# A change to a kernel

A Trainium2 kernel in raw Bass. Each change is traced through the code before it is run; then its result is given, and at the end why.

## The inputs

From the reference program:

~~~python
kernel_name = 'mk_macaron_d1_jaxref_r4_d1dc18'
~~~

The reference program's inputs, by name, type and shape:

~~~text
L0_attn_x: float32 [16, 512, 256]
L0_attn_Wq: float32 [256, 256]
L0_attn_bq: float32 [256]
L0_attn_Wk: float32 [256, 256]
L0_attn_bk: float32 [256]
L0_attn_Wv: float32 [256, 256]
L0_attn_bv: float32 [256]
L0_attn_Wo: float32 [256, 256]
L0_attn_bo: float32 [256]
L0_ffn_sim_matrix: float32 [256, 16]
L0_ffn_gates: float32 [16]
L0_ffn_q_proj: float32 [16, 256, 64]
L0_ffn_k_proj: float32 [16, 256, 64]
L0_ffn_v_proj: float32 [16, 256, 64]
L0_ffn_o_proj: float32 [16, 64, 256]
~~~

## The kernel

This version passes the check below. Parts that the changes do not touch are left out, as marked.

~~~python
from contextlib import ExitStack
import concourse.bass as bass
from concourse import mybir
F32 = mybir.dt.float32
BF16 = mybir.dt.bfloat16
ALU = mybir.AluOpType
ACT = mybir.ActivationFunctionType
ds = bass.ds
P = 128
NB, T, D = 16, 512, 256
KC = D // P
TPB = T // P
TILES = NB * TPB
H, HD = 16, D // 16
HG = 4
GROUPS = H // HG
E, ED = 16, 64
QKV = 3 * ED
TOPK = 31
ROUNDS = (TOPK + 7) // 8
LAST = TOPK - 8 * (ROUNDS - 1) - 1
TH = 8 * (ROUNDS - 1) + LAST
PASSES = 2 * ROUNDS - 1
GANG = 8
LIGHT = (1, 3, 5,)
FOUND = 8 * (ROUNDS - 1)
ORDER = [(p, i, k) for p in range(GANG // 2) for k in range(PASSES) for i in range(2) if k < PASSES - 2 or 2 * p + i not in LIGHT]
STEEP = 2.0 ** 80
LOWER = 2.0 ** 40
STEEPER = 2.0 ** 110
MASKED = -1.0e30
BIG = 3.0e38
CTXW = HG * (HD + 1)
SPAN = 64
UNITS, PAIRS, QUADS = SPAN, SPAN // 2, SPAN // 4
TILE = SPAN // TPB
RING = 16
HALF = RING // 2
RINGX = 7
FIRST, LOOP, FINAL = -2, (2, 13), 17
TURN = 2
SC, EV, TOP, OUTS, GAP, TR, PTE, PV, CT, CTT, CTX = 2, 3, 4, 10, 11, 16, 17, 18, 19, 20, 21
LOW, LCOPY, LTOP, LPICK, LTH = 6, 6, 8, 9, 10
AT = {
    "a": {k: v - 2 * TILE for k, v in {
        "ctx_rec": 69, "ctx_norm": 71, "ctxT": 72, "x": 74, "x_mean": 75, "x_sq": 76, "x_rstd": 77, "h": 78,
        "hT": 79, "h_rinv": 79, "lg": 81, "shift": 82, "top": 83, "pair": 84, "repl": 85, "gate": 87,
        "gate_exp": 88, "gate_em": 89, "gate_sum": 90, "rw": 91, "rwT": 92, "rw_st": 93, "hs": 96, "qkv": 104,
        "qkT": 105, "sc": 107, "sc_max": 107, "sc_nmax": 109, "sc_exp": 110, "sc_rec": 111, "sc_norm": 112,
        "pT": 114, "rb2": 110, "attT": 116, "mix": 117, "y": 119, "out": 120,
    }.items()},
    "b": {k: v - SPAN for k, v in {
        "x_ld": -51, "x_sum": -48, "x_mean": -47, "x_sq": -46, "x_rstd": -45, "h": -44, "hT": -43, "h_rinv": -43,
        "lg": -41, "shift": -40, "top": -39, "pair": -38, "repl": -37, "gate": -34, "gate_exp": -33,
        "gate_em": -32, "gate_sum": -31, "rw": -30, "rwT": -29, "rw_st": -28, "hs": -24, "qkv": -16, "qkT": -15,
        "sc": -14, "sc_max": -13, "sc_nmax": -11, "sc_exp": -10, "sc_rec": -9, "sc_norm": -8, "pT": -6,
        "rb2": -10, "attT": -4, "mix": -3, "y": 0, "y_mean": 2, "y_sq": 3, "y_rstd": 4, "y_norm": 5, "xn": 8,
    }.items()},
}
PROJ = {"Q0": 57 - SPAN, "K0": 59 - SPAN, "V0": 61 - SPAN, "V1": 62 - SPAN, "Q1": 68 - SPAN, "K1": 70 - SPAN}
VMOVE = 7
FILLS = {
    "a": {k: (AT["a"][k], TILE, TILES) for k in ("ctxT", "x", "hT", "lg", "rwT", "qkT", "sc", "pT", "attT", "y")},
    "b": {k: (AT["b"][k], TILE, TILES) for k in ("hT", "lg", "rwT", "qkT", "sc", "pT", "attT", "y", "xn")}
    | {k: (s, SPAN, NB) for k, s in PROJ.items()},
}
CHUNKS = {(n, c): (AT[n]["hs"] + 2 * c, TILE, TILES) for n in "ab" for c in range(4)}
GROUPED = {n: (AT[n]["qkv"], TILE, TILES) for n in "ab"}
MIXES = {n: (AT[n]["mix"], TILE, TILES) for n in "ab"}
class Window:
    def __init__(self, v, lo, hi, turn=1, ahead=0):
        self.v, self.lo, self.hi, self.turn, self.ahead = v, lo, hi, turn, ahead
    def count(self, k, c):
        return self.v * (self.turn * k) + (self.ahead * k + c) if k else c
def due(w, j, slot, period, total):
    if (j - slot) % period:
        return None
    k, c = SPAN // period, (j - slot) // period
    lo, hi = k * w.lo + c, k * w.hi + c
    if hi < 0 or lo >= total:
        return None
    assert 0 <= lo and hi < total
    return w.count(k, c), c
SOON = {"SC": {0: -4, 1: 1, 2: 7, 3: 10}, "EV": {0: -3, 1: 2, 2: 8, 3: 11},
        "TOP": {0: -3, 1: -2, 2: 2, 3: 4, 4: 8, 5: 10, 6: 13, 7: 15}}
def soon(w, j, key, slot, period, total):
    k = SPAN // period
    if w.lo == w.hi:
        for n, at in SOON[key].items():
            if w.lo * SPAN + j == at:
                return n, n - k * w.lo
    at = due(w, j, slot, period, total)
    return None if at and w.lo == w.hi and at[0] in SOON[key] else at
def earlier(w, j, events):
    k_all = c_all = 0
    for slot, period, total in events:
        k, c = SPAN // period, -((slot - j) // period)
        lo, hi = k * w.lo + c, k * w.hi + c
        if hi <= 0:
            continue
        if lo >= total:
            c_all += total
        elif w.lo == w.hi:
            c_all += min(max(lo, 0), total)
        else:
            assert 0 <= lo and hi <= total
            k_all, c_all = k_all + k, c_all + c
    return w.count(k_all, c_all)
def passed(w, c, k):
    p, i = c % GANG // 2, c % 2
    return w.count(SPAN // GANG * len(ORDER), c // GANG * len(ORDER) + ORDER.index((p, i, k)) + 1)
def light(w, j, slot):
    for k, u in enumerate(LIGHT):
        if at := due(w, j, slot + u // 2 * 2, GANG, SPAN // GANG * NB):
            n, c = at
            return n * len(LIGHT) + k, c * len(LIGHT) + k, GANG * c + u
    return None
def fill(n, w, j):
    return earlier(w, j, FILLS[n].values())
def build(nc, x, wqk, bqk, wv, bv, wo, bo, sim, gates, wf, wof, out):
    with ExitStack() as ctx:
        def sb(name, *shape, dtype=F32):
            return ctx.enter_context(nc.sbuf_tensor(name, list(shape), dtype))
        def bank(name):
            return ctx.enter_context(nc.psum_tensor(name, [P, 512], F32))
        def sem(name):
            return ctx.enter_context(nc.semaphore(name))
# ... lines 128 to 150 left out
        QT = sb("QT", P, 2, 2, T)
        KT = sb("KT", P, 2, T)
        V = sb("V", P, TPB, H, 2 * HD)
        Vst = sb("Vst", P, TPB, D)
        S = sb("S", P, RING, T)
        W = sb("W", P, 2, T)
        M8 = sb("M8", P, RING, 8 * ROUNDS)
        OUT = sb("OUT", P, HALF, T, dtype=BF16)
        LM = sb("LM", P, 2, T, dtype=BF16)
        XL = sb("XL", P, 2, T)
# ... lines 161 to 173 left out
        ctxT = sb("ctxT", P, KC, P)
        x1r = sb("x1r", P, RINGX * D)
        RB = sb("RB", P, 2, 4, P)
        HS = sb("HS", P, 2, 4, KC, P)
# ... lines 178 to 180 left out
        xn = sb("xn", P, D)
        smy, mny, vsy, vey, rstdy, nmry = (sb(n, P, 1) for n in ("smy", "mny", "vsy", "vey", "rstdy", "nmry"))
        class Job:
            def __init__(self, n):
                self.n = n
                self.at = AT[n]
                self.x = sb(f"x_{n}", P, TPB, D)
                self.h = sb(f"h_{n}", P, D)
                self.junk = sb(f"junk_{n}", P, D)
                self.hT = sb(f"hT_{n}", P, 2, KC * P)
                self.Lr, self.L, self.R, self.fb, self.fb2, self.pos, self.mk, self.RL, self.eg, self.em, self.rw = (
                    sb(f"{k}_{n}", P, E) for k in ("Lr", "L", "R", "fb", "fb2", "pos", "mk", "RL", "eg", "em", "rw"))
                self.v8 = sb(f"v8_{n}", P, 8)
                self.mr8 = sb(f"mr8_{n}", P, 8)
                (self.sm, self.mn, self.vs, self.ve, self.rstd, self.nmr, self.ss, self.sg, self.rinv, self.na,
                 self.nv, self.gs, self.rgs, self.mxr, self.nm, self.rs, self.rrs) = (
                    sb(f"{k}_{n}", P, 1) for k in ("sm", "mn", "vs", "ve", "rstd", "nmr", "ss", "sg", "rinv", "na",
                                                   "nv", "gs", "rgs", "mxr", "nm", "rs", "rrs"))
                self.rwT = sb(f"rwT_{n}", E, P)
                self.qk = sb(f"qk_{n}", P, 2 * ED)
                self.v = sb(f"v_{n}", P, TPB, 2, ED)
                self.qT = sb(f"qT_{n}", ED, P)
                self.kT = sb(f"kT_{n}", ED, T)
                self.Sr = sb(f"Sr_{n}", P, T)
                self.PTf = sb(f"PTf_{n}", P, T)
                self.attT = sb(f"attT_{n}", P, P)
                self.rows = nc.dram_tensor(f"rows_{n}", (2, E, P), F32, kind="Internal").ap()
                self.F = bank(f"pF{n}")
                self.sem = {k: sem(f"{k}_{n}") for k in (
                    "full", "read", "x_in", "x_sum", "x_mean", "x_sq", "x_eps", "x_rstd", "x_bias", "h_norm", "h_sq",
                    "h_guard", "h_rinv", "shift", "top", "pair", "repl", "gate", "gate_exp", "gate_em", "gate_sum",
                    "gate_rec", "rw", "rw_st", "sc_max", "sc_nmax", "sc_exp", "sc_rec", "sc_norm")}
# ... lines 213 to 221 left out
        LD_ATT = 5 * GROUPS + 4
# ... lines 223 to 234 left out
        s_hs, s_qk, s_qr, s_rb2, s_mix, s_yd = (sem(n) for n in ("s_hs", "s_qk", "s_qr", "s_rb2", "s_mix", "s_yd"))
        block = ctx.enter_context(nc.Block())
        def wait(eng, s, v):
            if not isinstance(v, int) or v > 0:
                eng.wait_ge(s, v)
        def held(eng, s, v):
            wait(eng, s, v)
            eng.sem_inc(s_passed[eng.engine], 1)
        def emit(eng, slot):
            for i in range(FIRST, LOOP[0]):
                for j in range(SPAN):
                    slot(Window(i, i, i), j)
            with eng.Fori(LOOP[0] // TURN, (LOOP[1] + 1) // TURN) as i:
                for a in range(TURN):
                    for j in range(SPAN):
                        slot(Window(i, LOOP[0] + a, LOOP[1] + 1 - TURN + a, TURN, a), j)
            for i in range(LOOP[1] + 1, FINAL + 1):
                for j in range(SPAN):
                    slot(Window(i, i, i), j)
        def tile(J, key, w, j, ahead=0):
            return due(w, j + ahead, J.at[key], TILE, TILES) if key in J.at else None
        def chunk_no(w, j):
            return earlier(w, j, CHUNKS.values())
        def at_proj(key, w, j):
            return due(w, j, PROJ[key], SPAN, NB)
        def at_end(J, key, t):
            if not isinstance(t, int) or key in ("x_rstd", "h_rinv", "y_rstd"):
                return False
            if J.n == "b":
                return t < TPB
            return t >= TILES - (3 if key in ("hs", "sc_nmax", "sc_rec", "mix") else 2)
        def power(eng, ns, src, v1, v2, op1, op2, guarded, out, exponent, guard_ready, out_ready, t):
            ops = (op1,) if op2 is None else (op1, op2)
            ns.tensor_scalar(guarded[:], src[:], v1, v2, *ops).then_inc(guard_ready, 1)
            eng.wait_ge(guard_ready, t + 1)
            ns.tensor_tensor(out[:], guarded[:], exponent[:, 0:1], ALU.pow).then_inc(out_ready, 1)
        def inverse(ends, out, of):
            if ends:
                return nc.vector.reciprocal(out[:], of[:])
            return nc.gpsimd.tensor_tensor(out[:], of[:], minus_one[:, 0:1], ALU.pow)
        def layer(eng, ns, J, w, j, ends):
            q = J.sem
            def mine(key, ahead=0):
                at = tile(J, key, w, j, ahead)
                return at if at and at_end(J, key, at[0]) == ends else None
            if at := mine("ctx_norm"):
                t, c = at
                eng.wait_ge(q["ctx_rec"], t + 1)
                src = ctxr[:, c % 2, :, :].rearrange("p g (h e) -> p g h e", h=HG)
                ns.tensor_tensor(ctxn[:], src[:, :, :, 0:HD],
                                        crec[:].unsqueeze(3).broadcast_to([P, GROUPS, HG, HD]), ALU.mult
                                        ).then_inc(q["ctx_norm"], 1)
            if at := mine("x_mean"):
                t, c = at
                if J.n == "b":
                    held(eng, q["x_sum"], t + 1)
                else:
                    held(eng, q["read"], fill("a", w, j + J.at["x"] - J.at["x_mean"]) + 1)
                ns.tensor_scalar(J.mn[:], J.sm[:], -1.0 / D, None, ALU.mult).then_inc(q["x_mean"], 1)
            if at := mine("x_rstd"):
                t, c = at
                held(eng, q["x_sq"], t + 1)
                power(eng, ns, J.vs, 1.0 / D, 1e-5, ALU.mult, ALU.add, J.ve, J.rstd, minus_half, q["x_eps"], q["x_rstd"], t)
                held(eng, q["x_rstd"], t + 1)
                ns.tensor_scalar(J.nmr[:], J.mn[:], J.rstd[:], None, ALU.mult).then_inc(q["x_bias"], 1)
            if at := mine("h_rinv"):
                t, c = at
                held(eng, q["h_sq"], t + 1)
                power(eng, ns, J.ss, 1e-24, None, ALU.max, None, J.sg, J.rinv, minus_half, q["h_guard"], q["h_rinv"], t)
            if at := mine("shift"):
                t, c = at
                eng.wait_ge(q["read"], fill(J.n, w, j + J.at["lg"] - J.at["shift"]) + 1)
                ns.tensor_tensor(J.L[:], J.Lr[:], sig[:], ALU.subtract).then_inc(q["shift"], 1)
            if at := mine("pair"):
                t, c = at
                held(eng, q["top"], t + 1)
                ns.tensor_copy(J.mr8[:, 0:2], J.v8[:, 0:2]).then_inc(q["pair"], 1)
            if at := mine("gate"):
                t, c = at
                g = q["gate"]
                if ends:
                    wait(eng, g, 7 * t)
                eng.wait_ge(q["repl"], t + 1)
                ns.tensor_tensor(J.fb[:], J.R[:], J.L[:], ALU.subtract).then_inc(g, 1)
                ns.tensor_scalar(J.na[:], J.v8[:, 0:1], 0.0, None, ALU.is_le).then_inc(g, 1)
                ns.tensor_scalar(J.pos[:], J.L[:], 0.0, None, ALU.is_gt).then_inc(g, 1)
                ns.tensor_scalar(J.RL[:], J.L[:], 0.0, None, ALU.max).then_inc(g, 1)
                ns.tensor_scalar(J.nv[:], J.v8[:, 0:1], 0.0, -1.0, ALU.max, ALU.mult).then_inc(g, 1)
                held(eng, g, 7 * t + 5)
# ... lines 324 to 326 left out
            if at := mine("gate_em"):
                t, c = at
                eng.wait_ge(q["gate_exp"], t + 1)
                ns.tensor_tensor(J.em[:], J.eg[:], J.mk[:], ALU.mult).then_inc(q["gate_em"], 1)
            if at := mine("rw"):
                t, c = at
                held(eng, q["gate_sum"], t + 1)
                inverse(ends, J.rgs, J.gs).then_inc(q["gate_rec"], 1)
                held(eng, q["gate_rec"], t + 1)
                ns.tensor_scalar(J.rw[:], J.em[:], J.rgs[:], None, ALU.mult).then_inc(q["rw"], 1)
            for k in range(4):
                if at := mine("hs", -2 * k):
                    t, c = at
                    m = chunk_no(w, j)
                    chunks = [ev for key, ev in CHUNKS.items() if key[1] % 2 == k % 2]
                    eng.wait_ge(s_rb[k % 2], 16 * earlier(w, j, chunks) + 16)
                    wait(eng, s_qk, m - 1)
                    if ends or isinstance(m, int) and m == 4 * TPB:
                        wait(eng, s_hs, m)
                    ns.tensor_tensor(
                        HS[:, k % 2, :, :, :],
                        J.hT[:, c % 2, :].rearrange("p (k t) -> p k t", k=KC).unsqueeze(1).broadcast_to([P, 4, KC, P]),
                        RB[:, k % 2, :, :].unsqueeze(2).broadcast_to([P, 4, KC, P]), ALU.mult).then_inc(s_hs, 1)
            if at := mine("sc_nmax"):
                t, c = at
                held(eng, q["sc_max"], t + 1)
                ns.tensor_scalar(J.nm[:], J.mxr[:], -ED ** -0.5, None, ALU.mult).then_inc(q["sc_nmax"], 1)
            if at := mine("sc_rec"):
                t, c = at
                held(eng, q["sc_exp"], t + 1)
                inverse(ends, J.rrs, J.rs).then_inc(q["sc_rec"], 1)
            if at := mine("mix"):
                t, c = at
                n = earlier(w, j, MIXES.values())
                eng.wait_ge(q["read"], fill(J.n, w, j + J.at["attT"] - J.at["mix"]) + 1)
                eng.wait_ge(s_rb2, 32 * n + 32)
                wait(eng, s_yd, n)
                ns.tensor_tensor(mixT[:], J.attT[:].unsqueeze(1).broadcast_to([P, 8, P]), RB2[:], ALU.mult
                                        ).then_inc(s_mix, 1)
            if at := mine("y_mean"):
                t, c = at
                held(eng, q["read"], fill("b", w, j + J.at["y"] - J.at["y_mean"]) + 1)
                ns.tensor_scalar(mny[:], smy[:], -1.0 / D, None, ALU.mult).then_inc(q["y_mean"], 1)
            if at := mine("y_rstd"):
                t, c = at
                held(eng, q["y_sq"], t + 1)
                power(eng, ns, vsy, 1.0 / D, 1e-5, ALU.mult, ALU.add, vey, rstdy, minus_half, q["y_eps"], q["y_rstd"], t)
                held(eng, q["y_rstd"], t + 1)
                ns.tensor_scalar(nmry[:], mny[:], rstdy[:], None, ALU.mult).then_inc(q["y_bias"], 1)
        x_t = x.rearrange("b (n p) d -> (b n) p d", p=P)
        out_t = out.rearrange("b (n p) d -> (b n) p d", p=P)
        @block.sync
        def _(sp):
# ... lines 380 to 406 left out
            def ffn(J, w, j):
# ... lines 408 to 413 left out
                        sp.dma_start(J.x[:, c % TPB, :], x_t[ds(t, 1)].rearrange("a p d -> (a p) d")).then_inc(q["x_in"], 16)
                if at := tile(J, "rw_st", w, j):
                    t, c = at
                    held(sp, q["read"], fill(J.n, w, j + J.at["rwT"] - J.at["rw_st"]) + 1)
                    if not (isinstance(t, int) and t < 2):
                        held(sp, s_mix, earlier(w, j + J.at["mix"] - J.at["rw_st"] - 2 * TILE, MIXES.values()) + 1)
                    sp.dma_start(J.rows[c % 2], J.rwT[:]).then_inc(q["rw_st"], 16)
                for k in range(4):
                    if at := tile(J, "hs", w, j, 3 - 2 * k):
                        t, c = at
                        held(sp, q["rw_st"], 16 * t + 16)
                        held(sp, s_hs, chunk_no(w, j + 3) - 1)
# ... lines 426 to 430 left out
                if at := tile(J, "rb2", w, j):
                    t, c = at
                    held(sp, q["rw_st"], 16 * t + 16)
                    held(sp, s_mix, earlier(w, j, MIXES.values()))
                    pairs = J.rows[c % 2].rearrange("(c o) t -> o c t", o=2)
                    for o in range(2):
                        sp.dma_start(RB2[o * ED:(o + 1) * ED, :, :], pairs[o].partition_broadcast(ED)
                                     ).then_inc(s_rb2, 16)
                if at := tile(J, "out", w, j):
                    t, c = at
                    held(sp, q["read"], fill("a", w, j + J.at["y"] - J.at["out"]) + 1)
                    sp.dma_start(out_t[ds(t, 1)].rearrange("a p d -> (a p) d"), y[:]).then_inc(q["out_st"], 16)
            def slot(w, j):
                for n in "ab":
                    ffn(jobs[n], w, j)
            emit(sp, slot)
            sp.wait_ge(jobs["a"].sem["out_st"], 16 * TILES)
        @block.tensor
        def _(pe):
# ... lines 450 to 458 left out
            def turn_bias():
                pe.wait_ge(s_ld_wo, 64)
                for c in range(KC):
                    nc.tensor.matmul(pO[0:1, 0:D], bv_col[:, c:c + 1], wo_sb[:, c, :], start=c == 0, stop=False)
                nc.tensor.matmul(pO[0:1, 0:D], ones[0:1, 0:1], bo_row[:, 0, :], start=False, stop=True).then_inc(s_bop, 1)
            def ffn(J, w, j):
                q, F = J.sem, J.F
                n = fill(J.n, w, j)
                if at := tile(J, "ctxT", w, j):
# ... lines 468 to 484 left out
                if at := tile(J, "hT", w, j):
# ... lines 486 to 491 left out
                if at := tile(J, "lg", w, j):
# ... lines 493 to 498 left out
                if at := tile(J, "rwT", w, j):
                    t, c = at
                    wait(pe, q["read"], n)
                    pe.wait_ge(q["rw"], t + 1)
                    nc.tensor.transpose(F[0:E, 0:P], J.rw[:], ident[:]).then_inc(q["full"], 1)
                if at := tile(J, "qkT", w, j):
                    t, c = at
                    wait(pe, q["read"], n)
                    held(pe, s_qr, earlier(w, j, GROUPED.values()))
                    for k in range(2):
                        mm = nc.tensor.transpose(F[0:ED, k * P:(k + 1) * P], J.qk[:, k * ED:(k + 1) * ED], ident[:])
                    mm.then_inc(q["full"], 1)
                if at := tile(J, "sc", w, j):
# ... lines 512 to 517 left out
                if at := tile(J, "pT", w, j):
                    t, c = at
                    wait(pe, q["read"], n)
                    pe.wait_ge(q["sc_norm"], t + 1)
                    for k in range(c % TPB + 1):
                        mm = nc.tensor.transpose(F[:, k * P:(k + 1) * P], J.Sr[:, k * P:(k + 1) * P], ident[:])
                    mm.then_inc(q["full"], 1)
                if at := tile(J, "attT", w, j):
# ... lines 526 to 531 left out
                if at := tile(J, "y", w, j, 1):
                    t, c = at
                    if isinstance(t, int) and (J.n, t) == ("b", 0):
                        pe.wait_ge(s_half, 1)
                    wait(pe, q["read"], fill(J.n, w, j + 1))
                    pe.wait_ge(s_mix, earlier(w, j + 1, MIXES.values()))
                    for k in range(4):
                        nc.tensor.matmul(F[:, 0:D], mixT[:, k, :], wof_sb[:, k, :], start=k == 0, stop=False)
                if at := tile(J, "y", w, j):
# ... lines 541 to 546 left out
                if at := tile(J, "xn", w, j):
# ... lines 548 to 553 left out
            def project(w, j):
                q, F = jobs["b"].sem, jobs["b"].F
                for c in range(2):
                    for i, key in enumerate((f"Q{c}", f"K{c}")):
                        if not at_proj(key, w, j):
                            continue
                        wait(pe, q["read"], fill("b", w, j))
                        for k in range(KC):
                            mm = nc.tensor.matmul(F[:], wqk_sb[:, i * KC + k, c * P:(c + 1) * P], xnT[:, k, :],
                                                  start=k == 0, stop=k == KC - 1)
                        mm.then_inc(q["full"], 1)
                    if at_proj(f"V{c}", w, j):
                        wait(pe, q["read"], fill("b", w, j))
                        for m in range(2):
                            for k in range(KC):
# ... lines 569 to 572 left out
            def scores(n, c):
                m, g = c % QUADS // GROUPS, c % GROUPS
                for h in range(HG):
                    r = 32 * h
                    nc.tensor.matmul(pST[h][:], QT[r:r + 32, g // 2, g % 2, m * P:(m + 1) * P], KT[r:r + 32, g // 2, :],
                                     start=True, stop=True).then_inc(s_sc, 1)
            def group(J, w, j):
                for k in range(4):
                    if at := tile(J, "hs", w, j, -1 - 2 * k):
                        t, c = at
                        if k == 0:
                            wait(pe, s_qr, earlier(w, j, GROUPED.values()))
                        if isinstance(t, int) and (J.n, t) == ("b", 0):
                            pe.wait_ge(s_ld_wf[k], 16)
                        pe.wait_ge(s_hs, chunk_no(w, j))
                        for e in range(4):
                            for i in range(KC):
                                at = (4 * k + e) * QKV
                                mm = nc.tensor.matmul(pQ[:, 0:QKV], HS[:, k % 2, e, i, :], wf_sb[:, i, at:at + QKV],
                                                      start=k + e + i == 0, stop=(k, e, i) == (3, 3, 1))
                        mm.then_inc(s_qk, 1)
            def slot(w, j):
                for n in "ab":
                    ffn(jobs[n], w, j)
                if (w.lo, j) == (-1, 0):
                    turn_bias()
                    pe.wait_ge(s_ld_att, 16 * LD_ATT)
                project(w, j)
                if at := due(w, j, TR, 4, QUADS * NB):
                    n, c = at
                    pe.wait_ge(s_ev, w.count(SPAN, 4 * (c + 4)) if w.lo != w.hi else min(4 * (n + 4), UNITS * NB))
                    for h in range(HG):
                        pe.wait_ge(s_gap, w.count(SPAN, 4 * c + h + 1))
                        r = (4 * c + h) % RING
                        for k in range(TPB):
                            keys = slice(k * P, (k + 1) * P)
                            nc.tensor.matmul(pST[h][:, keys], S[:, r, keys], ident[:], is_transpose=True,
                                             start=True, stop=False)
                            mm = nc.tensor.matmul(pST[h][:, keys], OUT[:, r % HALF, keys], steep[:], start=False, stop=True)
                        mm.then_inc(s_pt, 1)
                if at := due(w, j, CTT, 4, QUADS * NB):
                    n, c = at
                    pe.wait_ge(s_oc, n + 1)
                    nc.tensor.transpose(pO[:, P:2 * P], cT[:], ident[:]).then_inc(s_ot, 1)
                if at := soon(w, j, "SC", SC, 4, QUADS * NB):
                    n, c = at
                    if c % QUADS in (0, 2):
                        key = "K0" if c % QUADS == 0 else "K1"
                        sl = PROJ[key] + (c - c % QUADS) * 4
                        pe.wait_ge(jobs["b"].sem["read"], fill("b", w, sl) + 1)
                    wait(pe, s_ev, w.count(SPAN, 4 * c))
                    wait(pe, s_pe, w.count(SPAN, 4 * (c - 3)))
                    scores(n, c)
                if at := due(w, j, PV, 4, QUADS * NB):
                    n, c = at
                    g = c % GROUPS
                    if c % QUADS < GROUPS:
                        pe.wait_ge(s_vm, w.count(GROUPS, c // QUADS * GROUPS + g + 1))
                    wait(pe, s_o, n)
                    pe.wait_ge(s_pe, w.count(SPAN, 4 * (c + 1)))
                    for k in range(TPB):
                        for h in range(HG):
                            mm = nc.tensor.matmul(pO[32 * h:32 * h + 32, 0:P], V[:, k, HG * g + h, :],
                                                  PTs[:, h, k * P:(k + 1) * P], start=k == 0, stop=k == TPB - 1)
                    mm.then_inc(s_pv, 1)
                for n in "ab":
                    group(jobs[n], w, j)
            emit(pe, slot)
        @block.scalar
        def _(act):
# ... lines 643 to 655 left out
                if at := tile(J, "x_sq", w, j):
# ... lines 657 to 667 left out
                if at := tile(J, "gate_exp", w, j):
# ... lines 669 to 671 left out
                if at := tile(J, "gate_sum", w, j):
# ... lines 673 to 675 left out
                if at := tile(J, "sc_exp", w, j):
# ... lines 677 to 681 left out
                if at := tile(J, "sc_norm", w, j):
# ... lines 683 to 686 left out
                if at := tile(J, "qkv", w, j):
# ... lines 688 to 702 left out
            def leave(J, w, j):
# ... lines 704 to 706 left out
                if tile(J, "ctxT", w, j):
                    act.wait_ge(q["full"], n)
                    nc.scalar.copy(ctxT[:], two).then_inc(q["read"], 1)
                if at := tile(J, "x", w, j):
                    t, c = at
                    act.wait_ge(q["full"], n)
                    nc.scalar.activation(J.x[:, c % TPB, :], F[:, 0:D], ACT.Copy, accum_out=J.sm[:]).then_inc(q["read"], 1)
                if at := tile(J, "hT", w, j):
                    t, c = at
                    if not (isinstance(t, int) and t < 2):
                        act.wait_ge(s_hs, chunk_no(w, j + J.at["hs"] + 6 - J.at["hT"] - 2 * TILE) + 1)
                    act.wait_ge(q["full"], n)
                    nc.scalar.copy(J.hT[:, c % 2, :], F[:, 0:D]).then_inc(q["read"], 1)
                if at := tile(J, "lg", w, j):
                    t, c = at
                    act.wait_ge(q["h_rinv"], t + 1)
                    act.wait_ge(q["full"], n)
                    nc.scalar.activation(J.Lr[:], F[:, 0:E], ACT.Copy, scale=J.rinv[:]).then_inc(q["read"], 1)
                if at := tile(J, "rwT", w, j):
                    t, c = at
                    wait(act, q["rw_st"], 16 * t)
                    act.wait_ge(q["full"], n)
                    nc.scalar.copy(J.rwT[:], F[0:E, 0:P]).then_inc(q["read"], 1)
                if at := tile(J, "qkT", w, j):
                    t, c = at
# ... lines 732 to 735 left out
                if at := tile(J, "sc", w, j):
# ... lines 737 to 740 left out
                if at := tile(J, "pT", w, j):
# ... lines 742 to 744 left out
                    nc.scalar.copy(J.PTf[:, 0:wide], F[:, 0:wide]).then_inc(q["read"], 1)
                if at := tile(J, "attT", w, j):
                    t, c = at
                    wait(act, s_mix, earlier(w, j, MIXES.values()))
                    act.wait_ge(q["full"], n)
                    nc.scalar.copy(J.attT[:], F[:, 0:P]).then_inc(q["read"], 1)
                if at := tile(J, "y", w, j):
                    t, c = at
# ... lines 753 to 760 left out
                if at := tile(J, "xn", w, j):
# ... lines 762 to 779 left out
                        nc.scalar.copy(Vst[:, 2 * c:2 * c + 2, :], F[:].rearrange("p (n m) -> p n m", n=2)
                                       ).then_inc(q["read"], 1)
            def slot(w, j):
                if (w.lo, j) == divmod(AT["b"]["hs"], SPAN):
                    act.wait_ge(s_ld_wof, 16)
                    nc.scalar.mul(wof_sb[:], wof_sb[:], 0.5).then_inc(s_half, 1)
                if (w.lo, j) == (-1, 0):
# ... lines 787 to 795 left out
                if at := soon(w, j, "EV", EV, 4, QUADS * NB):
                    n, c = at
                    wait(act, s_pt, w.count(SPAN, 4 * (c - 3)))
                    for h in range(HG):
                        act.wait_ge(s_sc, w.count(SPAN, 4 * c + h + 1))
                        nc.scalar.copy(S[:, (4 * c + h) % RING, :], pST[h][:]).then_inc(s_ev, 1)
                if at := due(w, j, PTE, 4, QUADS * NB):
# ... lines 803 to 857 left out
        def _(dve):
# ... lines 859 to 880 left out
            nc.vector.memset(V[:, :, :, HD:HD + 1], 1.0).then_inc(s_ini, 1)
            dve.wait_ge(s_ini, 3)
            def ffn(J, w, j):
                q = J.sem
                if at := tile(J, "ctx_rec", w, j):
                    t, c = at
                    held(dve, s_o, GROUPS * t + GROUPS)
                    nc.vector.reciprocal(crec[:], ctxr[:, c % 2, :, :].rearrange("p g (h e) -> p g h e", h=HG)[:, :, :, HD]
                                         ).then_inc(q["ctx_rec"], 1)
                if at := tile(J, "top", w, j):
                    t, c = at
                    held(dve, q["shift"], t + 1)
                    nc.vector.max(J.v8[:], J.L[:]).then_inc(q["top"], 1)
                if at := tile(J, "repl", w, j):
                    t, c = at
                    held(dve, q["pair"], t + 1)
                    nc.vector.match_replace(J.R[:], J.mr8[:], J.L[:], -BIG).then_inc(q["repl"], 1)
                if at := tile(J, "sc_max", w, j):
                    t, c = at
                    held(dve, q["read"], fill(J.n, w, j + J.at["sc"] - J.at["sc_max"]) + 1)
                    nc.vector.reduce_max(J.mxr[:], J.Sr[:, 0:(c % TPB + 1) * P], axis=mybir.AxisListType.X
                                         ).then_inc(q["sc_max"], 1)
            def last_round(w, j):
                if at := light(w, j, LTOP):
                    n, c, u = at
                    held(dve, s_lx, n + 1)
                    nc.vector.max(M8[:, u % RING, FOUND:FOUND + 8], XL[:, c % 2, :]).then_inc(s_ltop, 1)
            def slot(w, j):
                if (w.lo, j) == (-1, 0):
                    dve.wait_ge(s_ld_att, 16 * LD_ATT)
                    nc.vector.tensor_tensor(kbias[:], bias[:, :, 0, 1], bias[:, :, 1, 1], ALU.add).then_inc(s_kb, 1)
                if at := soon(w, j, "TOP", TOP, 2, PAIRS * NB):
                    n, c = at
                    src = [S[:, (2 * c + i) % RING, :] for i in range(2)]
                    for p, i, k in ORDER:
                        u = 2 * c + i
                        if p != c % (GANG // 2):
                            continue
                        m = M8[:, u % RING, k // 2 * 8:k // 2 * 8 + 8]
                        if k == 0:
                            held(dve, s_ev, w.count(SPAN, u + 1))
                        else:
                            held(dve, s_tk, passed(w, u, k - 1))
                        if k % 2 == 0:
                            nc.vector.max(m, src[i]).then_inc(s_tk, 1)
                        else:
                            nc.vector.match_replace(W[:, i, :], m, src[i], -BIG).then_inc(s_tk, 1)
                            src[i] = W[:, i, :]
                        if (i, k) == (1, 1):
                            last_round(w, j)
                if soon(w, j, "TOP", TOP, 2, PAIRS * NB) is None:
                    last_round(w, j)
                for n in "ab":
                    ffn(jobs[n], w, j)
                    layer(dve, nc.vector, jobs[n], w, j, True)
# ... lines 936 to 956 left out
            def ffn(J, w, j):
                layer(pool, nc.gpsimd, J, w, j, False)
            def slot(w, j):
                if at := light(w, j, LCOPY):
                    n, c, u = at
                    r = u % RING
                    wait(pool, s_ltop, n - 1)
                    pool.wait_ge(s_low, n + 1)
                    nc.gpsimd.tensor_tensor(XL[:, c % 2, :], S[:, r, :], LM[:, c % 2, :], ALU.subtract).then_inc(s_lx, 1)
                if at := light(w, j, LPICK):
                    n, c, u = at
                    r = u % RING
                    held(pool, s_low, n + 1)
                    nc.gpsimd.tensor_scalar(pos[:], cnt[:, c % 2, :], -1.0 / LOWER, -float(TH + 1), ALU.mult, ALU.max).then_inc(s_lpos, 1)
                    wait(pool, s_lval, n)
                    held(pool, s_lpos, n + 1)
                    nc.gpsimd.tensor_scalar(pick[:], iota[:], pos[:], None, ALU.is_equal).then_inc(s_lpick, 1)
                    pool.wait_ge(s_lpick, n + 1)
                    wait(pool, s_lth, n - 1)
                    pool.wait_ge(s_ltop, n + 1)
                    nc.gpsimd.tensor_tensor(picked[:, c % 2, :], pick[:], M8[:, r, FOUND - 1:FOUND + 7], ALU.mult
                                            ).then_inc(s_lval, 1)
                for n in "ab":
                    ffn(jobs[n], w, j)
            emit(pool, slot)
def kernel(**inputs):
# ... lines 983 to 986 left out
    def heads(w):
        w = w.reshape(GROUPS, HG, HD, -1)
        w = np.concatenate([w, np.zeros_like(w)], axis=2)
        return w.reshape(GROUPS, P, -1)
    def by_chunk(w):
        return w.reshape(-1, P, w.shape[-1]).transpose(1, 0, 2)
# ... lines 993 to 1009 left out
    args = [nc.dram_tensor(f"in_{k}", a.shape, mybir.dt.from_np(a.dtype), kind="ExternalInput").ap()
            for k, a in arrays.items()]
    out = nc.dram_tensor("out_y", (NB, T, D), F32, kind="ExternalOutput").ap()
# ... lines 1013 to 1016 left out
~~~

## The check

Each version is built for the chip and then run in the instruction-level simulator with its race detector on. The run must end, and the outputs must be finite and agree with the reference within bounds. A version can fail by a data race, a semaphore race, a deadlock, NaN or inf, wrong values, a read of memory that it has not written, or a refusal by the build. The simulator fills memory that was never written with NaN and refuses most reads of bytes that still belong to an earlier tile.

## Change 1, to the kernel above

~~~diff
--- before.py
+++ after.py
@@ -45,28 +45,64 @@
     "a": {k: v - 2 * TILE for k, v in {
         "ctx_rec": 69, "ctx_norm": 71, "ctxT": 72, "x": 74, "x_mean": 75, "x_sq": 76, "x_rstd": 77, "h": 78,
         "hT": 79, "h_rinv": 79, "lg": 81, "shift": 82, "top": 83, "pair": 84, "repl": 85, "gate": 87,
-        "gate_exp": 88, "gate_em": 89, "gate_sum": 90, "rw": 91, "rwT": 92, "rw_st": 93, "hs": 96, "qkv": 104,
+        "gate_exp": 88, "gate_em": 89, "gate_sum": 90, "rw": 91, "rwT": 92, "rw_st": 93, "hs0": 96, "hs1": 98, "hs2": 100, "hs3": 102, "qkv": 104,
         "qkT": 105, "sc": 107, "sc_max": 107, "sc_nmax": 109, "sc_exp": 110, "sc_rec": 111, "sc_norm": 112,
         "pT": 114, "rb2": 110, "attT": 116, "mix": 117, "y": 119, "out": 120,
     }.items()},
     "b": {k: v - SPAN for k, v in {
         "x_ld": -51, "x_sum": -48, "x_mean": -47, "x_sq": -46, "x_rstd": -45, "h": -44, "hT": -43, "h_rinv": -43,
         "lg": -41, "shift": -40, "top": -39, "pair": -38, "repl": -37, "gate": -34, "gate_exp": -33,
-        "gate_em": -32, "gate_sum": -31, "rw": -30, "rwT": -29, "rw_st": -28, "hs": -24, "qkv": -16, "qkT": -15,
+        "gate_em": -32, "gate_sum": -31, "rw": -30, "rwT": -29, "rw_st": -28, "hs0": -24, "hs1": -22, "hs2": -20, "hs3": -18, "qkv": -16, "qkT": -15,
         "sc": -14, "sc_max": -13, "sc_nmax": -11, "sc_exp": -10, "sc_rec": -9, "sc_norm": -8, "pT": -6,
         "rb2": -10, "attT": -4, "mix": -3, "y": 0, "y_mean": 2, "y_sq": 3, "y_rstd": 4, "y_norm": 5, "xn": 8,
     }.items()},
 }
+LASTS = {
+    59: {k: v + 3 * TILE - SPAN for k, v in AT["a"].items()} | {
+        "sc_max": 59, "sc_nmax": 59, "sc_exp": 60, "sc_rec": 60, "sc_norm": 61, "pT": 61, "rb2": 58, "attT": 62,
+        "mix": 63, "y": 67, "out": 68},
+    60: {
+        "ctx_rec": 36, "ctx_norm": 36, "ctxT": 37, "x": 40, "x_mean": 40, "x_sq": 41, "x_rstd": 41, "h": 42,
+        "hT": 42, "h_rinv": 42, "lg": 45, "shift": 45, "top": 47, "pair": 47, "repl": 48, "gate": 48,
+        "gate_exp": 49, "gate_em": 49, "gate_sum": 50, "rw": 50, "rwT": 51, "rw_st": 51, "hs0": 56, "hs1": 58,
+        "hs2": 60, "hs3": 62, "qkv": 64, "qkT": 64, "sc": 68, "sc_max": 68, "sc_nmax": 68, "sc_exp": 69,
+        "sc_rec": 69, "sc_norm": 70, "pT": 70, "rb2": 68, "attT": 71, "mix": 72, "y": 75, "out": 76},
+    61: {
+        "ctx_rec": 52, "ctx_norm": 52, "ctxT": 53, "x": 56, "x_mean": 56, "x_sq": 57, "x_rstd": 57, "h": 58,
+        "hT": 58, "h_rinv": 58, "lg": 60, "shift": 60, "top": 61, "pair": 61, "repl": 62, "gate": 62,
+        "gate_exp": 63, "gate_em": 63, "gate_sum": 64, "rw": 64, "rwT": 65, "rw_st": 66, "hs0": 69, "hs1": 74,
+        "hs2": 79, "hs3": 84, "qkv": 86, "qkT": 87, "sc": 88, "sc_max": 88, "sc_nmax": 88, "sc_exp": 90,
+        "sc_rec": 90, "sc_norm": 91, "pT": 92, "rb2": 88, "attT": 93, "mix": 94, "y": 96, "out": 97},
+    62: {
+        "ctx_rec": 66, "ctx_norm": 66, "ctxT": 69, "x": 72, "x_mean": 72, "x_sq": 73, "x_rstd": 73, "h": 74,
+        "hT": 76, "h_rinv": 75, "lg": 77, "shift": 77, "top": 78, "pair": 78, "repl": 79, "gate": 79,
+        "gate_exp": 80, "gate_em": 80, "gate_sum": 81, "rw": 81, "rwT": 81, "rw_st": 82, "hs0": 88, "hs1": 90,
+        "hs2": 92, "hs3": 94, "qkv": 96, "qkT": 97, "sc": 98, "sc_max": 98, "sc_nmax": 98, "sc_exp": 99,
+        "sc_rec": 99, "sc_norm": 100, "pT": 100, "rb2": 98, "attT": 101, "mix": 102, "y": 104, "out": 105},
+    63: {
+        "ctx_rec": 82, "ctx_norm": 82, "ctxT": 82, "x": 83, "x_mean": 83, "x_sq": 84, "x_rstd": 84, "h": 85,
+        "hT": 85, "h_rinv": 85, "lg": 86, "shift": 86, "top": 87, "pair": 87, "repl": 88, "gate": 88,
+        "gate_exp": 89, "gate_em": 89, "gate_sum": 90, "rw": 90, "rwT": 91, "rw_st": 91, "hs0": 97, "hs1": 99,
+        "hs2": 101, "hs3": 103, "qkv": 105, "qkT": 105, "sc": 106, "sc_max": 106, "sc_nmax": 106, "sc_exp": 107,
+        "sc_rec": 107, "sc_norm": 108, "pT": 108, "rb2": 106, "attT": 109, "mix": 110, "y": 112, "out": 113},
+}
+def slot_of(n, key, t):
+    if n == "a" and t in LASTS:
+        return (NB - 1) * SPAN + LASTS[t][key]
+    return AT[n][key] + t * TILE
+def events(n, key):
+    last = [t for t in LASTS if n == "a"]
+    return [(AT[n][key], TILE, TILES - len(last))] + [(slot_of(n, key, t), SPAN, 1) for t in last]
 PROJ = {"Q0": 57 - SPAN, "K0": 59 - SPAN, "V0": 61 - SPAN, "V1": 62 - SPAN, "Q1": 68 - SPAN, "K1": 70 - SPAN}
 VMOVE = 7
 FILLS = {
-    "a": {k: (AT["a"][k], TILE, TILES) for k in ("ctxT", "x", "hT", "lg", "rwT", "qkT", "sc", "pT", "attT", "y")},
-    "b": {k: (AT["b"][k], TILE, TILES) for k in ("hT", "lg", "rwT", "qkT", "sc", "pT", "attT", "y", "xn")}
-    | {k: (s, SPAN, NB) for k, s in PROJ.items()},
+    "a": [ev for k in ("ctxT", "x", "hT", "lg", "rwT", "qkT", "sc", "pT", "attT", "y") for ev in events("a", k)],
+    "b": [ev for k in ("hT", "lg", "rwT", "qkT", "sc", "pT", "attT", "y", "xn") for ev in events("b", k)]
+    + [(s, SPAN, NB) for s in PROJ.values()],
 }
-CHUNKS = {(n, c): (AT[n]["hs"] + 2 * c, TILE, TILES) for n in "ab" for c in range(4)}
-GROUPED = {n: (AT[n]["qkv"], TILE, TILES) for n in "ab"}
-MIXES = {n: (AT[n]["mix"], TILE, TILES) for n in "ab"}
+CHUNKS = [[ev for n in "ab" for ev in events(n, f"hs{k}")] for k in range(4)]
+GROUPED = [ev for n in "ab" for ev in events(n, "qkv")]
+MIXES = [ev for n in "ab" for ev in events(n, "mix")]
 class Window:
     def __init__(self, v, lo, hi, turn=1, ahead=0):
         self.v, self.lo, self.hi, self.turn, self.ahead = v, lo, hi, turn, ahead
@@ -116,7 +152,7 @@
             return n * len(LIGHT) + k, c * len(LIGHT) + k, GANG * c + u
     return None
 def fill(n, w, j):
-    return earlier(w, j, FILLS[n].values())
+    return earlier(w, j, FILLS[n])
 def build(nc, x, wqk, bqk, wv, bv, wo, bo, sim, gates, wf, wof, out):
     with ExitStack() as ctx:
         def sb(name, *shape, dtype=F32):
@@ -252,9 +288,18 @@
                 for j in range(SPAN):
                     slot(Window(i, i, i), j)
         def tile(J, key, w, j, ahead=0):
-            return due(w, j + ahead, J.at[key], TILE, TILES) if key in J.at else None
+            if w.lo == w.hi and J.n == "a" and key in J.at:
+                for t in LASTS:
+                    if SPAN * w.lo + j + ahead == slot_of("a", key, t):
+                        return t, t - TPB * w.lo
+            at = due(w, j + ahead, J.at[key], TILE, TILES) if key in J.at else None
+            return None if at and w.lo == w.hi and J.n == "a" and at[0] in LASTS else at
+        def apart(J, t, key, other, back=0):
+            if isinstance(t, int):
+                return slot_of(J.n, other, t - back) - slot_of(J.n, key, t)
+            return J.at[other] - J.at[key] - back * TILE
         def chunk_no(w, j):
-            return earlier(w, j, CHUNKS.values())
+            return earlier(w, j, sum(CHUNKS, []))
         def at_proj(key, w, j):
             return due(w, j, PROJ[key], SPAN, NB)
         def at_end(J, key, t):
@@ -262,7 +307,7 @@
                 return False
             if J.n == "b":
                 return t < TPB
-            return t >= TILES - (3 if key in ("hs", "sc_nmax", "sc_rec", "mix") else 2)
+            return t >= TILES - (3 if key[:2] == "hs" or key in ("sc_nmax", "sc_rec", "mix") else 2)
         def power(eng, ns, src, v1, v2, op1, op2, guarded, out, exponent, guard_ready, out_ready, t):
             ops = (op1,) if op2 is None else (op1, op2)
             ns.tensor_scalar(guarded[:], src[:], v1, v2, *ops).then_inc(guard_ready, 1)
@@ -289,7 +334,7 @@
                 if J.n == "b":
                     held(eng, q["x_sum"], t + 1)
                 else:
-                    held(eng, q["read"], fill("a", w, j + J.at["x"] - J.at["x_mean"]) + 1)
+                    held(eng, q["read"], fill("a", w, j + apart(J, t, "x_mean", "x")) + 1)
                 ns.tensor_scalar(J.mn[:], J.sm[:], -1.0 / D, None, ALU.mult).then_inc(q["x_mean"], 1)
             if at := mine("x_rstd"):
                 t, c = at
@@ -303,7 +348,7 @@
                 power(eng, ns, J.ss, 1e-24, None, ALU.max, None, J.sg, J.rinv, minus_half, q["h_guard"], q["h_rinv"], t)
             if at := mine("shift"):
                 t, c = at
-                eng.wait_ge(q["read"], fill(J.n, w, j + J.at["lg"] - J.at["shift"]) + 1)
+                eng.wait_ge(q["read"], fill(J.n, w, j + apart(J, t, "shift", "lg")) + 1)
                 ns.tensor_tensor(J.L[:], J.Lr[:], sig[:], ALU.subtract).then_inc(q["shift"], 1)
             if at := mine("pair"):
                 t, c = at
@@ -335,10 +380,10 @@
                 held(eng, q["gate_rec"], t + 1)
                 ns.tensor_scalar(J.rw[:], J.em[:], J.rgs[:], None, ALU.mult).then_inc(q["rw"], 1)
             for k in range(4):
-                if at := mine("hs", -2 * k):
+                if at := mine(f"hs{k}"):
                     t, c = at
                     m = chunk_no(w, j)
-                    chunks = [ev for key, ev in CHUNKS.items() if key[1] % 2 == k % 2]
+                    chunks = CHUNKS[k % 2] + CHUNKS[k % 2 + 2]
                     eng.wait_ge(s_rb[k % 2], 16 * earlier(w, j, chunks) + 16)
                     wait(eng, s_qk, m - 1)
                     if ends or isinstance(m, int) and m == 4 * TPB:
@@ -357,8 +402,8 @@
                 inverse(ends, J.rrs, J.rs).then_inc(q["sc_rec"], 1)
             if at := mine("mix"):
                 t, c = at
-                n = earlier(w, j, MIXES.values())
-                eng.wait_ge(q["read"], fill(J.n, w, j + J.at["attT"] - J.at["mix"]) + 1)
+                n = earlier(w, j, MIXES)
+                eng.wait_ge(q["read"], fill(J.n, w, j + apart(J, t, "mix", "attT")) + 1)
                 eng.wait_ge(s_rb2, 32 * n + 32)
                 wait(eng, s_yd, n)
                 ns.tensor_tensor(mixT[:], J.attT[:].unsqueeze(1).broadcast_to([P, 8, P]), RB2[:], ALU.mult
@@ -414,12 +459,12 @@
                         sp.dma_start(J.x[:, c % TPB, :], x_t[ds(t, 1)].rearrange("a p d -> (a p) d")).then_inc(q["x_in"], 16)
                 if at := tile(J, "rw_st", w, j):
                     t, c = at
-                    held(sp, q["read"], fill(J.n, w, j + J.at["rwT"] - J.at["rw_st"]) + 1)
+                    held(sp, q["read"], fill(J.n, w, j + apart(J, t, "rw_st", "rwT")) + 1)
                     if not (isinstance(t, int) and t < 2):
-                        held(sp, s_mix, earlier(w, j + J.at["mix"] - J.at["rw_st"] - 2 * TILE, MIXES.values()) + 1)
+                        held(sp, s_mix, earlier(w, j + apart(J, t, "rw_st", "mix", 2), MIXES) + 1)
                     sp.dma_start(J.rows[c % 2], J.rwT[:]).then_inc(q["rw_st"], 16)
                 for k in range(4):
-                    if at := tile(J, "hs", w, j, 3 - 2 * k):
+                    if at := tile(J, f"hs{k}", w, j, 3):
                         t, c = at
                         held(sp, q["rw_st"], 16 * t + 16)
                         held(sp, s_hs, chunk_no(w, j + 3) - 1)
@@ -431,14 +476,14 @@
                 if at := tile(J, "rb2", w, j):
                     t, c = at
                     held(sp, q["rw_st"], 16 * t + 16)
-                    held(sp, s_mix, earlier(w, j, MIXES.values()))
+                    held(sp, s_mix, earlier(w, j, MIXES))
                     pairs = J.rows[c % 2].rearrange("(c o) t -> o c t", o=2)
                     for o in range(2):
                         sp.dma_start(RB2[o * ED:(o + 1) * ED, :, :], pairs[o].partition_broadcast(ED)
                                      ).then_inc(s_rb2, 16)
                 if at := tile(J, "out", w, j):
                     t, c = at
-                    held(sp, q["read"], fill("a", w, j + J.at["y"] - J.at["out"]) + 1)
+                    held(sp, q["read"], fill("a", w, j + apart(J, t, "out", "y")) + 1)
                     sp.dma_start(out_t[ds(t, 1)].rearrange("a p d -> (a p) d"), y[:]).then_inc(q["out_st"], 16)
             def slot(w, j):
                 for n in "ab":
@@ -504,7 +549,7 @@
                 if at := tile(J, "qkT", w, j):
                     t, c = at
                     wait(pe, q["read"], n)
-                    held(pe, s_qr, earlier(w, j, GROUPED.values()))
+                    held(pe, s_qr, earlier(w, j, GROUPED))
                     for k in range(2):
                         mm = nc.tensor.transpose(F[0:ED, k * P:(k + 1) * P], J.qk[:, k * ED:(k + 1) * ED], ident[:])
                     mm.then_inc(q["full"], 1)
@@ -534,7 +579,7 @@
                     if isinstance(t, int) and (J.n, t) == ("b", 0):
                         pe.wait_ge(s_half, 1)
                     wait(pe, q["read"], fill(J.n, w, j + 1))
-                    pe.wait_ge(s_mix, earlier(w, j + 1, MIXES.values()))
+                    pe.wait_ge(s_mix, earlier(w, j + 1, MIXES))
                     for k in range(4):
                         nc.tensor.matmul(F[:, 0:D], mixT[:, k, :], wof_sb[:, k, :], start=k == 0, stop=False)
                 if at := tile(J, "y", w, j):
@@ -578,10 +623,10 @@
                                      start=True, stop=True).then_inc(s_sc, 1)
             def group(J, w, j):
                 for k in range(4):
-                    if at := tile(J, "hs", w, j, -1 - 2 * k):
+                    if at := tile(J, f"hs{k}", w, j, -1):
                         t, c = at
                         if k == 0:
-                            wait(pe, s_qr, earlier(w, j, GROUPED.values()))
+                            wait(pe, s_qr, earlier(w, j, GROUPED))
                         if isinstance(t, int) and (J.n, t) == ("b", 0):
                             pe.wait_ge(s_ld_wf[k], 16)
                         pe.wait_ge(s_hs, chunk_no(w, j))
@@ -714,7 +759,7 @@
                 if at := tile(J, "hT", w, j):
                     t, c = at
                     if not (isinstance(t, int) and t < 2):
-                        act.wait_ge(s_hs, chunk_no(w, j + J.at["hs"] + 6 - J.at["hT"] - 2 * TILE) + 1)
+                        act.wait_ge(s_hs, chunk_no(w, j + apart(J, t, "hT", "hs3", 2)) + 1)
                     act.wait_ge(q["full"], n)
                     nc.scalar.copy(J.hT[:, c % 2, :], F[:, 0:D]).then_inc(q["read"], 1)
                 if at := tile(J, "lg", w, j):
@@ -745,7 +790,7 @@
                     nc.scalar.copy(J.PTf[:, 0:wide], F[:, 0:wide]).then_inc(q["read"], 1)
                 if at := tile(J, "attT", w, j):
                     t, c = at
-                    wait(act, s_mix, earlier(w, j, MIXES.values()))
+                    wait(act, s_mix, earlier(w, j, MIXES))
                     act.wait_ge(q["full"], n)
                     nc.scalar.copy(J.attT[:], F[:, 0:P]).then_inc(q["read"], 1)
                 if at := tile(J, "y", w, j):
@@ -780,7 +825,7 @@
                         nc.scalar.copy(Vst[:, 2 * c:2 * c + 2, :], F[:].rearrange("p (n m) -> p n m", n=2)
                                        ).then_inc(q["read"], 1)
             def slot(w, j):
-                if (w.lo, j) == divmod(AT["b"]["hs"], SPAN):
+                if (w.lo, j) == divmod(AT["b"]["hs0"], SPAN):
                     act.wait_ge(s_ld_wof, 16)
                     nc.scalar.mul(wof_sb[:], wof_sb[:], 0.5).then_inc(s_half, 1)
                 if (w.lo, j) == (-1, 0):
@@ -897,7 +942,7 @@
                     nc.vector.match_replace(J.R[:], J.mr8[:], J.L[:], -BIG).then_inc(q["repl"], 1)
                 if at := tile(J, "sc_max", w, j):
                     t, c = at
-                    held(dve, q["read"], fill(J.n, w, j + J.at["sc"] - J.at["sc_max"]) + 1)
+                    held(dve, q["read"], fill(J.n, w, j + apart(J, t, "sc_max", "sc")) + 1)
                     nc.vector.reduce_max(J.mxr[:], J.Sr[:, 0:(c % TPB + 1) * P], axis=mybir.AxisListType.X
                                          ).then_inc(q["sc_max"], 1)
             def last_round(w, j):
~~~

### Trace

1. The diff in order.
   - AT: "hs" becomes hs0 to hs3, at +0, +2, +4, +6.
   - LASTS: hand-set slots for tiles 59 to 63 of job a, relative to slot 960. `slot_of` and `events` read them.
   - FILLS, CHUNKS, GROUPED and MIXES become lists of events. `fill` and `chunk_no` follow.
   - `tile`: in unrolled windows the LASTS tiles fire at their own slots. `apart` gives the slot distance between two keys.
   - `at_end`: key test on `key[:2]`.
   - layer: x_mean, shift, hs, mix waits (`read`, s_rb, s_qk, s_hs, s_rb2, s_yd).
   - sync: rw_st, hs loads, rb2, out waits.
   - tensor: qkT, y, hs waits. scalar: hT, attT waits and the `divmod` key. vector: sc_max wait.
   - No buffer, shape or bank is new.

2. Do the counts still work? A LASTS event is `(slot_of, SPAN, 1)`. In `earlier`, k = 1 and c = -((slot - j) // 64). For mix of 61, slot 960+94 = 1054: in window 16 at j = 30 (slot 1054), c = -(1024 // 64) = -16, lo = 0, so it is not counted. At j = 31, c = -(1023 // 64) = -15, lo = 1, so it is counted. For window 13, j = 63 and the earliest slot, 981: 918 // 64 = 14, hi = -1, skipped by `if hi <= 0`. The shortened main event has total 59. At the loop's end, ctx_rec gives 52 + ceil((63-37)/16) = 54, under 59, so the assert holds.

3. Does `tile` keep the pair (t, c)? It returns `t, t - TPB * w.lo`, and `due` gives c = t - 4w as well. Parities of c % 2 and c % TPB agree. "x_ld" is absent from job a, and `key in J.at` guards the lookup. Every a key appears in each LASTS row, so no KeyError follows.

4. Does pFa's fill order collide? Slots after 960: tile 58 has qkT 41, sc 43, pT 50, attT 52, y 55. Tile 59: rwT 44, qkT 57, sc 59, pT 61, attT 62, y 67. Tile 60: ctxT 37, x 40, hT 42, lg 45, rwT 51, qkT 64, sc 68, pT 70, attT 71, y 75. Tile 61: 53, 56, 58, 60, 65, 87, 88, 92, 93, 96. Tile 62: 69, 72, 76, 77, 81, 97, 98, 100, 101, 104. Tile 63: 82, 83, 85, 86, 91, 105, 106, 108, 109, 112. All differ, and the early y slots (54, 66, 74, 95, 103, 111) hold no fill. `wait(pe, q["read"], n)` serialises them.

5. Is ctx_rec too early? Tile 63's last quad is c = 255, with CTX at 21 + 1020 = 1041 = 960+81. ctx_rec stands at 82 and has `held(dve, s_o, GROUPS * t + GROUPS)`. Tile 60: CTX at 33, ctx_rec 36. The wait closes this.

6. Same-slot pairs on ScalarE, such as h 42 with hT 42 and sc_norm 61 with pT 61, depend on whether ffn runs before leave in its slot. Those lines are left out, so nothing rests on them.

7. rows reuse. The sync code does `held(sp, s_mix, earlier(w, j + apart(J, t, "rw_st", "mix", 2), MIXES) + 1)`, so rw_st of t waits for mix of t-2. In the base, rw_st is 93 and mix of t-2 is 117 - 32 = 85, eight slots earlier. With LASTS:
   - t = 60: rw_st 51, mix 58 at 53: SP stalls on a later slot.
   - t = 61: rw_st 66, mix 59 at 63.
   - t = 62: rw_st 82, mix 60 at 72.
   - t = 63: rw_st 91, mix 61 at 94: SP stalls on a later slot.
   Can the two stalls resolve?

8. t = 60. SP stops in slot 51. After rw_st in that slot comes the load for hs3 of 59 (54 - 3 = 51), which Pool consumes at slot 54. Mix 58 stands at Pool slot 53, ahead of 54, and its rb2 was loaded at SP slot 46. Mix 58 runs without the stalled load, so SP moves on. Closed by slot order on Pool.

9. t = 63. SP, window 16, j = 27 (slot 91). The wait value is the number of mixes before slot 91 + 3 = 94: 64 of job b (its last at -67 + 1008 = 941) plus a's tiles 0 to 60, that is 61, so 125. Plus 1 gives s_mix >= 126. Only mix 61 makes the 126th increment.
   In the same SP slot, after that wait, stands `for k in range(4): if at := tile(J, f"hs{k}", w, j, 3)`. With k = 3, j + 3 = slot 94, which is hs3 of tile 62. So the RB load for hs3 of 62 lies behind the s_mix wait.

10. Who runs mix 61? `at_end` gives t >= 64 - 3 = 61 for "mix" and for keys starting "hs". Both mix of 61 and hs3 of 62 are therefore on VectorE, in one call `layer(dve, nc.vector, jobs[n], w, j, True)` at slot 94. In `layer` the hs loop is written before `if at := mine("mix")`. So VectorE first executes `eng.wait_ge(s_rb[k % 2], 16 * earlier(w, j, chunks) + 16)` for k = 3, and the mix comes later on the same in-order queue. The overview page of the Trainium skill says that each engine has its own instruction stream and that engines synchronise only through semaphores; the PSUM page calls VectorE's queue strict FIFO.

11. Could s_rb[1] reach that value otherwise? `chunks = CHUNKS[1] + CHUNKS[3]` counts every odd chunk before slot 94, hs1 of 62 (slot 90) included, and adds one more load. The DMA lines are left out, but they sit inside the SP loop, where `held(sp, s_hs, chunk_no(w, j + 3) - 1)` gates each load into a half of RB. That one load per chunk raises s_rb is read from the 16-per-chunk wait. A later odd chunk's load (63, slot 99) stands behind the same SP wait. Nothing else printed fills RB.

12. The cycle: SP slot 91 waits for s_mix 126, from VectorE's mix 61. VectorE slot 94 waits before that mix for s_rb[1], from the load that SP issues after its wait. Neither depends on timing.

13. Remaining hunks. hT's wait: tile 62, hT 76, hs3 of 60 at 62, earlier. Tile 63: hT 85, hs3 of 61 at 84, earlier. Tile 61: hT 58, hs3 of 59 at 54, earlier. The out, x_mean, shift and sc_max waits name the intended fill through `apart`. No fault met before slot 91 is found in the printed lines.

14. Weighing: counters, bank order and ctx timing hold. The SP and VectorE cycle near the end is certain on every schedule, so the run is forecast to hang with tile 63's rw_st and tile 62's hs3 waiting on each other.

Verdict before the run: it deadlocks (chance of passing: 5 in 100).

### Result

The version failed with a data race.

~~~text
RaceCondition: Single-core race (core 0)
WRITE(qk_a) without proper synchronization with prior op READ(qk_a) which is PE instruction #20986, but this WRITE is only synchronized with PE instructions through #20985.
Prior Instruction I-12750 :  PE Matmult out=[dt.float32@pFa_set:[[512, 64], [1, 128]]] in=[dt.float32@ident_set:[[128, 128], [1, 128]], dt.float32@qk_a_set:[[128, 128], [1, 64]]] start_tensor_calc=True stop_tensor_calc=True is_transpose=True tile_size=(128, 64) tile_position=(0, 0) 
Current Instruction I-22586 : ACT TensorCopy wait:S[s_qk]>=500 out=[dt.float32@qk_a_set:[[128, 128], [1, 128]]] in=[dt.float32@pQ_set:[[512, 128], [1, 128]]] 
~~~

## Trying a fix

The READ is PE instruction #20986, a transpose of qk_a; the ACT WRITE waits for s_qk>=500 and is ordered only behind #20985. 500 is four chunks times 125 groups: 64 of job b and tiles 0 to 60 of job a. `LASTS` gives tile 60 `"qkv": 64, "qkT": 64`; `earlier` leaves out an event in its own slot, so `held(pe, s_qr, earlier(w, j, GROUPED))` asks for 124, and PE reads before tile 60's write. Tile 63 has the same slip at 105. Each qkv must stand before its qkT: slots 63 and 104 do so, whatever ScalarE's order within a slot. Separately, steps 9 to 12 prove a cycle that this race precedes; rw_st of 63 must follow slot 91, where SP loads hs3 of 62.

~~~diff
--- before.py
+++ after.py
@@ -66,5 +66,5 @@
         "hT": 42, "h_rinv": 42, "lg": 45, "shift": 45, "top": 47, "pair": 47, "repl": 48, "gate": 48,
         "gate_exp": 49, "gate_em": 49, "gate_sum": 50, "rw": 50, "rwT": 51, "rw_st": 51, "hs0": 56, "hs1": 58,
-        "hs2": 60, "hs3": 62, "qkv": 64, "qkT": 64, "sc": 68, "sc_max": 68, "sc_nmax": 68, "sc_exp": 69,
+        "hs2": 60, "hs3": 62, "qkv": 63, "qkT": 64, "sc": 68, "sc_max": 68, "sc_nmax": 68, "sc_exp": 69,
         "sc_rec": 69, "sc_norm": 70, "pT": 70, "rb2": 68, "attT": 71, "mix": 72, "y": 75, "out": 76},
     61: {
@@ -83,6 +83,6 @@
         "ctx_rec": 82, "ctx_norm": 82, "ctxT": 82, "x": 83, "x_mean": 83, "x_sq": 84, "x_rstd": 84, "h": 85,
         "hT": 85, "h_rinv": 85, "lg": 86, "shift": 86, "top": 87, "pair": 87, "repl": 88, "gate": 88,
-        "gate_exp": 89, "gate_em": 89, "gate_sum": 90, "rw": 90, "rwT": 91, "rw_st": 91, "hs0": 97, "hs1": 99,
-        "hs2": 101, "hs3": 103, "qkv": 105, "qkT": 105, "sc": 106, "sc_max": 106, "sc_nmax": 106, "sc_exp": 107,
+        "gate_exp": 89, "gate_em": 89, "gate_sum": 90, "rw": 90, "rwT": 91, "rw_st": 92, "hs0": 97, "hs1": 99,
+        "hs2": 101, "hs3": 103, "qkv": 104, "qkT": 105, "sc": 106, "sc_max": 106, "sc_nmax": 106, "sc_exp": 107,
         "sc_rec": 107, "sc_norm": 108, "pT": 108, "rb2": 106, "attT": 109, "mix": 110, "y": 112, "out": 113},
 }
~~~

At slots 64 and 105 the `GROUPED` count now includes the tile's own qkv. The last chunks run on PE at 63 and 104, so the ScalarE waits can be met. SP issues hs3 of 62 in slot 91 and waits for mix 61 only in slot 92, still ahead of tile 63's hs0 load at 94. No fill slot moves. The main risk is another same-slot pair or buffer reuse in left-out ScalarE lines; a pass is somewhat more likely than not. Chance of passing: 66 in 100.

The patched version passed the check.

The run confirms that the patched tables pass; neither hunk was tested alone, and no chip ran it. The qkT waits now include their own copies, 125 and 128, and the SP cycle is gone: a cure. It moves three events by one slot each. The ScalarE copy behind "qkv" is in left-out lines; that it raises `s_qr` once per group is read from the printed waits. "Each qkv must stand before its qkT" and "rw_st of 63 must follow slot 91" are too strong: adding the own copy to the `s_qr` count, or another rows wait, would also do.

## Why change 1 failed

Deciding rule, from the code: `earlier` counts only events in slots strictly before j, so a wait built on it, unless the own event is added to the count, covers a tile's own producer only when that producer has an earlier slot. The base kernel had the same `s_qr` wait, protected by 104 and 105 (-16 and -15 in job b).

A chip would be harmed. The overview page says engines synchronise only through semaphores, so the transpose can read tile 59's values or a mixture.

The rule for the cycle, whose hang was not run: a wait on an in-order queue must not stand ahead of work on which its own increment depends. With rw_st of 63 at slot 92, SP issues the load for hs3 of 62 first, VectorE passes that chunk and reaches mix 61, and the increment comes.

The trace in hindsight. Step 4 listed "qkT 64" and "105" but checked only that fills of `pFa` differ; it never set "qkv" beside them. Step 6 looked at same-slot pairs on ScalarE alone, and no step looked at this pair between ScalarE and PE. Step 2 had already worked out that an event in slot j itself is not counted, and that was never applied to `GROUPED`. Step 13's statement that no fault is met before slot 91 and step 14's claim that the counters hold do not survive this, and the reported failure was this race, not the forecast hang.

The cycle of steps 9 to 12 recounts correctly, but it lies after the reported race.

To carry over. When a schedule table is edited and wait values count events strictly before a slot, check every producer and consumer pair across engines for a producer slot that is equal to or later than the slot from which the wait counts, since the wait then omits the consumer's own producer unless it is added to the count.
